# A change to a kernel

A Trainium2 kernel in raw Bass. Each change is traced through the code before it is run; then its result is given, and at the end why.

## The inputs

From the reference program:

~~~python
kernel_name = 'mk_gnn_ffn_d2_gnn_r16_f707b8'
~~~

The reference program's inputs, by name, type and shape:

~~~text
x: float32 [3125, 256]
src: int32 [100000]
dst: int32 [100000]
edge_attr_64: float32 [100000, 64]
L0_gnn_W1: float32 [320, 512]
L0_gnn_b1: float32 [512]
L0_gnn_W2: float32 [512, 256]
L0_gnn_b2: float32 [256]
L0_ffn_gate_w: float32 [256, 16]
L0_ffn_gate_b: float32 [16]
L0_ffn_w1: float32 [16, 256, 512]
L0_ffn_w2: float32 [16, 256, 512]
L0_ffn_w3: float32 [16, 512, 256]
L1_gnn_W: float32 [256, 256]
L1_gnn_b: float32 [256]
L1_ffn_attention_mask: float32 [8, 1, 1, 256]
L1_ffn_wr: float32 [256, 1]
L1_ffn_br: float32 [1]
L1_ffn_w1: float32 [256, 1024]
L1_ffn_b1: float32 [1024]
L1_ffn_w2: float32 [1024, 256]
L1_ffn_b2: float32 [256]
~~~

## The kernel

This version passes the check below. Parts that the changes do not touch are left out, as marked.

~~~python
from contextlib import ExitStack
import concourse.bass as bass
from concourse import mybir
ALU = mybir.AluOpType
ACT = mybir.ActivationFunctionType
AX = mybir.AxisListType
F32 = mybir.dt.float32
BF16 = mybir.dt.bfloat16
F16 = mybir.dt.float16
I32 = mybir.dt.int32
U32 = mybir.dt.uint32
N = 3125
NT = 25
D = 256
NE = 100000
E0 = 782
EL = NE - 127 * E0
EC = 784
CH = 782
SL = 1848
SLP = 1920
NSB = SLP // 128
# ... lines 23 to 25 left out
GE = 1024
NG = 98
NQ = NG + NT - 1
LASTROW = (NE - GE) // 8
PADS = NG * GE - NE
RA = 8
G_ALL = 24
DB = 6
NX = 16
HID = 512
# ... lines 36 to 51 left out
NCS = EC // 8
OHS = ((0, 9), (9, 18), (18, NT))
G0 = 4
HB = 28600
# ... lines 56 to 64 left out
ALL_PAIRS = [pr for p in PAIRS for pr in p]
NP_ = len(ALL_PAIRS)
TBANK = [7] * 10 + [7, 0, 1]
OBANK = [3] * 5 + [6] * 5 + [6, 2, 7]
# ... lines 69 to 76 stand in the diff
    def __init__(self, arena, at=0):
        self.arena, self.at = arena, at
    def __call__(self, shape, dt=F32):
        n = 1
        for s in shape:
            n *= s
        words = n if dt not in (BF16, F16) else (n + 1) // 2
        assert self.at + words <= HB, (self.at, words)
        v = self.arena[:, self.at:self.at + words]
        self.at += words
        if dt in (BF16, F16):
            v = v.bitcast(dt)[:, 0:n]
        elif dt != F32:
            v = v.bitcast(dt)
        if len(shape) == 2:
            v = v.rearrange("p (a b) -> p a b", b=shape[1])
        elif len(shape) == 3:
            v = v.rearrange("p (a b c) -> p a b c", b=shape[1], c=shape[2])
        return v
class Lane:
    def __init__(self, e):
        self.e, self.got, self.n, self.at = e, {}, {}, None
    def wait_ge(self, sem, val):
        if val > self.got.get(sem.name, 0):
            self.e.wait_ge(sem, val)
            self.got[sem.name] = val
    def done(self, ins, sem):
        ins.then_inc(sem, 1)
        self.n[sem.name] = self.n.get(sem.name, 0) + 1
        self.at = (sem, self.n[sem.name])
        return self.at
    def hold(self):
        if self.at:
            self.wait_ge(*self.at)
def bc(ap, axis, n):
    v = ap.unsqueeze(axis)
    shape = list(v.shape)
    shape[axis] = n
    return v.broadcast_to(shape)
def row(v):
    return v.rearrange("(a n) -> a n", a=1)
# ... lines 118 to 131 left out
def program(nc, x, src, dst, attr, gW1, gb1, gW2, gb2, gate_w, gate_b, ew1, ew2, ew3,
            cW, cb, amask, wr, br, fw1, fb1, fw2, fb2, out):
    ctx = ExitStack()
    with ctx:
        def sb(name, shape, dt=F32):
            return ctx.enter_context(nc.sbuf_tensor(name, shape, dt))
        def sem(name):
            return ctx.enter_context(nc.semaphore(name))
        def sems(name, n):
            return [sem(f"{name}{i}") for i in range(n)]
        PS = [ctx.enter_context(nc.psum_tensor(f"ps{i}", [128, 512], F32)) for i in range(8)]
        X = sb("X", [128, NT, D])
        XB = sb("XB", [128, NT, D])
        ident = sb("ident", [128, 128])
        iof = sb("iof", [128, 128])
        iop = sb("iop", [128, 1])
        tri = sb("tri", [128, 128])
        ones = sb("ones", [128, 128])
# ... lines 150 to 152 left out
        w1b = wka[:, 0:1024].rearrange("p (k n) -> p k n", k=2)
        w2g = wka[:, 1024:2048].rearrange("p (k n) -> p k n", k=4)
        f2 = wka[:, :].rearrange("p (k n) -> p k n", k=8)
        agg = wkb[:, 0:NT * 65].rearrange("p (t f) -> p t f", f=65)
        w1a = wkb[0:64, NT * 65:NT * 65 + HID]
        f1 = wkb[:, 0:2048].rearrange("p (k n) -> p k n", k=2)
        b1g = sb("b1g", [128, 4])
        b2g = sb("b2g", [128, D])
        gw = sb("gw", [128, 2, NX])
        gb = sb("gb", [128, NX])
        cWT = sb("cWT", [128, 2, D])
        cbr = sb("cbr", [128, D])
        wrr = sb("wrr", [128, D])
        brr = sb("brr", [128, 1])
        fb1c = sb("fb1c", [128, 8])
        fb2r = sb("fb2r", [128, D])
        CB = sb("CB", [128, SLP], BF16)
        BB = sb("BB", [128, SLP], BF16)
# ... lines 171 to 176 left out
        tok_in = sb("tok_in", [128, NS], U32)
        epsc = sb("epsc", [128, 1])
        neg1 = sb("neg1", [1, PADS], I32)
        io16 = sb("io16", [128, NX])
# ... lines 181 to 189 left out
        notfirst = sb("notfirst", [128, NX, NT], BF16)
        upto = sb("upto", [128, 128], BF16)
        onesb = sb("onesb", [128, 128], BF16)
        io64f = sb("io64f", [128, NS])
        ones16 = sb("ones16", [128, 128], F16)
# ... lines 195 to 203 stand in the diff
        cidx = sb("cidx", [128, NSB], U32)
        nod = sb("nod", [128, KT])
        spread = sb("spread", [128, KR])
        cnt42 = sb("cnt42", [128, KT])
        cnt128 = sb("cnt128", [128, NSB])
        yidx = sb("yidx", [128, KT], U32)
        tab = sb("tab", [128, 8, 15], I32)
        late = sb("late", [128, NR])
        slo = sb("slo", [128, EC], BF16)
        shi = sb("shi", [128, EC], BF16)
        cn = sb("cn", [128, NT])
        ei = sb("ei", [128, NS], I32)
        newx = sb("newx", [128, NS], I32)
        tok_out = sb("tok_out", [128, NS], U32)
        arena = sb("arena", [128, HB])
        xt_d = nc.dram_tensor("xt_scr", [NT * 128, D], F32).ap()
        y2_d = nc.dram_tensor("y2_scr", [NT * 256, D], F32).ap()
        a_d = nc.dram_tensor("a_scr", [SL * 75 * 128], F16).ap()
        xh_d = nc.dram_tensor("xh_scr", [NT * 128, D], F32).ap()
        x3_d = nc.dram_tensor("x3_scr", [NT * 128, D], F32).ap()
        y_d = nc.dram_tensor("y_scr", [NT * 128, 512], F16).ap()
# ... lines 225 to 241 stand in the diff
        tmp = ca([NQ])
        sp2 = ca([KR])
        carry = ca([2, 65])
        r1 = ca([DB, 512])
        drel = ca([NQ, 8], BF16)
        ring = ca([RA, 512])
        lo = ca([DB, 8, 65], BF16)
        Di = Cut(arena, ca.at)([GE], I32)
        Df = Cut(arena, ca.at + GE)([GE])
        oh = ca([DB * 2, 128, 4], BF16)
        ringb = ring.bitcast(BF16).rearrange("p a (r f two) -> p a r f two", two=2, f=64)
# ... lines 253 to 259 stand in the diff
        io16j = Cut(arena, TOP)([SLP], F16)
        counts = Cut(arena, TOP + SLP // 2)([SLP])
        ca = Cut(arena, TOP)
        Hg = ca([NSB, 128], I32)
        Dg = ca([NSB, 128], I32)
        Sg = ca([NSB, 128], I32)
        Cf = Dg.bitcast(F32)
        Bf = Sg.bitcast(F32)
        ca = Cut(arena, 10240)
        cWn = ca([2, D])
        weights_at = ca.at
        CT = ca([2, 512])
        XT1 = ca([2, 512])
        lg = ca([NT, NX])
        mx = ca([NT, 8])
        mi = ca([NT, 8], U32)
        HT = ca([2, 4, 512])
        mlp_end = ca.at
        part = Cut(arena, D + 3 * EC)([NT * 256])
        assert D + 3 * EC + NT * 256 <= 10240
# ... lines 280 to 284 left out
        ca = Cut(arena, mlp_end)
        idb = ca([NT, 2], BF16)
        M = ca([NX, NT, 2], BF16)
        inc = ca([NX, NT])
        place = ca([NX, NT, 2])
        full = ca([NX], I32)
        end = ca([NX])
        base = ca([NX])
        slot = ca([NT * 2])
        cmp = ca([NS, NX])
        iv = ca([2, NT * 2], I32)
# ... lines 296 to 299 left out
        assert ca.at <= TOP
        ca = Cut(arena, weights_at)
# ... lines 302 to 306 left out
        ca = Cut(arena)
# ... lines 308 to 322 left out
        ohb_end = ca2.at
        ohl = ca2([4 * 4, 128, 2], BF16)
        ohh = ca2([4 * 4, NT, 2], BF16)
        ev = Cut(arena, 6144)([NEV, 16, 128], F16)
        ca = Cut(arena)
        yv = ca([KT, 512], F16)
        yhl = ca([NT, 512], F16)
        ab = Cut(arena, HB - NAB * 640)([NAB, 1280], F16)
        assert HB - NAB * 640 + AB0 * 640 >= ohb_end
        gr = Cut(arena, ca.at)([RG * 2, 512])
        CT2 = ca([2, 2, 256])
        cz = ca([2, D])
        jk = ca([D])
        wsum = ca([NT])
        wm = ca([NT])
        ca = Cut(arena)
        XT3 = ca([2, 2, 512])
        HT3 = ca([8, 512])
        xg = ca([NR, D])
        ohr = ca([8, 128, 4], BF16)
        x3g = ca([NR, D])
        yz = ca([2, D])
        cmp3 = ca([15, NT], BF16)
        cand = ca([15], I32)
        cnt3 = ca([15])
        hit = ca([15])
        thr = ca([1], I32)
# ... lines 350 to 355 left out
        posi = ca([NT], I32)
        rlo = ca([32], BF16)
        rhi = ca([NT], I32)
        pl = ca([NT], I32)
        hi1 = ca([NT, NR], BF16)
        rid = ca([NT, 2 * NR], BF16)
        ids = ca([NR])
        gid = ca([NR], U32)
        sid = ca([NR], U32)
# ... lines 365 to 374 stand in the diff
        ld_yv = sems("ld_yv", NYV)
        st_xt = sem("st_xt")
        ld_e1, ld_e2, ld_e3 = sems("ld_e1_", NW), sems("ld_e2_", NW), sems("ld_e3_", NW)
        ld_xs = sems("ld_xs", 4)
# ... lines 379 to 381 left out
        st_x3, st_out, st_fin = sem("st_x3"), sem("st_out"), sem("st_fin")
        ld_xg = sems("ld_xg", len(GROUPS3))
        g_iota = sem("g_iota")
        (a_part, a_seg, a_cry, a_sum, a_sq, a_rs, a_xh0, a_xt, a_ct, a_ht, a_xh1, a_xt1, a_once, a_cols, a_xT, a_silu, a_adj,
         a_xn, a_yh, a_ct2, a_xh3, a_xt3, a_h3, a_scl) = (sem("a_" + n) for n in (
            "part", "seg", "cry", "sum", "sq", "rs", "xh0", "xt", "ct", "ht", "xh1", "xt1", "once", "cols", "xT", "silu", "adj",
            "xn", "yh", "ct2", "xh3", "xt3", "h3", "scl"))
        (v_own, v_once, v_pad, v_goff, v_cmp, v_drel, v_r1, v_oh, v_lo, v_agg, v_hp, v_ohl, v_x1, v_ag1, v_nm1, v_lg, v_ex,
         v_hid, v_yb, v_onehot, v_c2, v_ag2, v_nm2, v_yl, v_ev, v_x3, v_ag3, v_nm3, v_res, v_cnt3,
         v_y) = (sem("v_" + n) for n in (
            "own", "once", "pad", "goff", "cmp", "drel", "r1", "oh", "lo", "agg", "hp", "ohl", "x1", "ag1", "nm1", "lg", "ex",
            "hid", "yb", "onehot", "c2", "ag2", "nm2", "yl", "ev", "x3", "ag3", "nm3", "res", "cnt3",
            "y"))
        (p_once, p_drel, p_seg, p_part, p_deg, p_xt, p_tp, p_hid, p_out, p_gt, p_gm, p_xT, p_h1, p_h2, p_y,
         p_cols, p_adj, p_k, p_t3, p_conv, p_tot, p_xt3, p_h3, p_y3) = (sem("p_" + n) for n in (
            "once", "drel", "seg", "part", "deg", "xt", "tp", "hid", "out", "gt", "gm", "xT", "h1", "h2", "y",
            "cols", "adj", "k", "t3", "conv", "tot", "xt3", "h3", "y3"))
# ... lines 399 to 422 stand in the diff
                r = eng.value_load(goff[0:1, k:k + 1], min_val=0, max_val=LASTROW)
                eng.dma_start(ring[:, k % RA, :], attr_v[bass.ds(r, 128), :]).then_inc(ld_ring[k % RA], 16)
                if k in (8, 10):
                    d_, s_ = (dc_d, dst) if k == 8 else (sc_d, src)
                    eng.dma_start(d_[0:cut1].rearrange("(p c) -> p c", c=1408),
                                  s_[0:cut1].rearrange("(p c) -> p c", c=1408)).then_inc(st_dc, 16)
# ... lines 429 to 445 stand in the diff
                    eng.dma_start(cbr[:, :], row(cb).broadcast_to([128, D])).then_inc(ld_w1, 16)
                    eng.dma_start(wrr[:, :], wr.rearrange("d o -> o d").broadcast_to([128, D])).then_inc(ld_w1, 16)
                if k == 32:
                    eng.dma_start(brr[:, :], br.rearrange("(a n) -> a n", a=1).broadcast_to([128, 1])).then_inc(ld_w1, 16)
                    eng.dma_start(fb1c[:, :], fb1.rearrange("(c p) -> p c", p=128), allow_slow_non_contiguous=True).then_inc(ld_w1, 16)
                    eng.dma_start(fb2r[:, :], row(fb2).broadcast_to([128, D])).then_inc(ld_w1, 16)
                if k == 40:
                    e.wait_ge(g_iota, G_ALL)
                    for j in range(2):
                        eng.dma_start(y2_d[j * NT * 128 + N:(j + 1) * NT * 128, :], azf[0:NT * 128 - N, 0:D]).then_inc(st_zero, 16)
            e.wait_ge(v_agg, NGR)
            eng.dma_start(cWn, cW.rearrange("(k p) n -> p k n", p=128)).then_inc(ld_cw, 16)
# ... lines 458 to 461 left out
            def expert_weights(i):
                s, m = i % NW, lane_slot(i)
                e.wait_ge(v_once, V_EI)
                e.wait_ge(v_once, V_SLOT)
                e.wait_ge(p_h2, i - NW + 1)
                fresh = eng.value_load(newx[0:1, m:m + 1], min_val=0, max_val=1)
                with eng.If(fresh):
                    r = eng.value_load(ei[0:1, m:m + 1], min_val=0, max_val=NX - 1)
                    eng.dma_start(W1[:, s, :, :], ev1[:, bass.ds(r * 2, 2), :]).then_inc(ld_e1[s], 16)
                    r = eng.value_load(ei[0:1, m:m + 1], min_val=0, max_val=NX - 1)
                    eng.dma_start(W2[:, s, :, :], ev2[:, bass.ds(r * 2, 2), :]).then_inc(ld_e2[s], 16)
# ... lines 473 to 476 left out
                e.wait_ge(p_once, P_IDS)
                fresh = eng.value_load(newx[0:1, m:m + 1], min_val=0, max_val=1)
                with eng.If(fresh):
                    r = eng.value_load(ei[0:1, m:m + 1], min_val=0, max_val=NX - 1)
                    eng.dma_start(W3[:, s, :, :], ev3[:, bass.ds(r * 4, 4), :]).then_inc(ld_e3[s], 16)
# ... lines 482 to 519 left out
            def pairs_in(g):
# ... lines 521 to 523 left out
                e.wait_ge(st_zero, 32)
# ... lines 525 to 528 left out
                for j in range(2):
                    eng.dma_start(gr[:, 2 * (g % RG):2 * (g % RG) + b - a, j * D:(j + 1) * D],
# ... lines 531 to 554 left out
        def pool_program(eng):
            e = Lane(eng)
            def iota(ap, pattern, sem_, base=0, cm=0):
                eng.iota(ap, pattern=pattern, base=base, channel_multiplier=cm,
                         allow_small_or_imprecise_dtypes=True).then_inc(sem_, 1)
# ... lines 560 to 567 stand in the diff
            iota(ioj[:, :], [[128, NSB]], g_iota, cm=1)
            iota(nod[:, :], [[KR, KT]], g_iota, base=3, cm=1)
            iota(spread[:, :], [[1, KR]], g_iota, cm=-3)
            eng.memset(azf, 0.0).then_inc(g_iota, 1)
            iota(io16[:, :], [[1, NX]], g_iota)
            iota(io25[:, :], [[128, NT]], g_iota)
            iota(iob25[:, :], [[1, NT]], g_iota)
            iota(iob2[:, :, :], [[1, 128], [0, 2]], g_iota)
            iota(io64[:, :], [[128, NS]], g_iota)
            iota(iop1[:, :], [[0, 1]], g_iota, base=1, cm=1)
            iota(iotk[:, :, :], [[1, NT], [NT, 2]], g_iota)
            eng.memset(notfirst[:, :, 1:NT], 1.0).then_inc(g_iota, 1)
            eng.memset(notfirst[:, :, 0:1], 0.0).then_inc(g_iota, 1)
# ... lines 581 to 595 stand in the diff
                m = lane_slot(i)
                e.wait_ge(v_once, V_IDS)
                e.wait_ge(st_xt, 16 * NGR)
                e.wait_ge(p_xT, i - 3)
                eng.indirect_dma_start(xsb[:, i % 4, :], None, xt_d,
                                       bass.IndirectOffsetOnAxis(ap=tok_in[:, m:m + 1], axis=0)).then_inc(ld_xs[i % 4], 16)
            for i in range(4):
                tokens(i)
            for i in range(NS):
# ... lines 605 to 608 left out
                eng.indirect_dma_start(
                    y2_d, bass.IndirectOffsetOnAxis(ap=tok_out[:, m:m + 1], axis=0), yb[:, i % 4, :], None,
                    bounds_check=NT * 256 - 1, oob_is_err=False).then_inc(st_ys[i % 4], 16)
            for k in range(KT):
# ... lines 613 to 617 left out
                eng.indirect_dma_start(yv[0:KR, k, :], None, y_d[0:y_rows(k), :],
                                       bass.IndirectOffsetOnAxis(ap=yidx[0:KR, k:k + 1], axis=0)).then_inc(ld_yv[k % NYV], 16)
# ... lines 620 to 631 left out
            def pull(r, into, frm, sem_):
                e.wait_ge(v_once, V_GID)
                e.wait_ge(st_x3, 16 * 2 * NP_)
                e.wait_ge(p_k, KT * len(PASSES))
                eng.indirect_dma_start(into[:, r, :], None, frm,
                                       bass.IndirectOffsetOnAxis(ap=gid[:, r:r + 1], axis=0)).then_inc(sem_, 16)
# ... lines 638 to 642 left out
            for r in range(NR):
                e.wait_ge(v_y, r + 1)
                e.wait_ge(v_once, V_SID)
                e.wait_ge(st_out, 16 * (NP_ + 1))
                eng.indirect_dma_start(
                    out, bass.IndirectOffsetOnAxis(ap=sid[:, r:r + 1], axis=0), x3g[:, r, :], None,
# ... lines 649 to 665 stand in the diff
            def x_turned(t):
                e.wait_ge(p_xt, t + 1)
                eng.activation(XB[:, t, :], PS[7][:, 0:256], ACT.Identity).then_inc(a_xt, 1)
            def parts_out(*units):
                for u in units:
# ... lines 671 to 682 stand in the diff
                    if m == part_slot(2 * u + 1) + 1 and u % 4 != 2:
                        parts_out(*((u,) if u % 4 < 2 else (u - 1, u)))
                window = eng.value_load(hqi[0:1, m:m + 1], min_val=0, max_val=NT - 1)
                e.wait_ge(p_seg, m + 1)
                if m + 1 < NQ:
                    eng.activation(carry[:, m % 2, :], PS[4 + m % 3][:, 0:65], ACT.Identity,
                                   scale=keep[:, m + 1:m + 2]).then_inc(a_cry, 1)
                e.wait_ge(a_seg, m)
                eng.activation(agg[:, bass.ds(window, 1), :].rearrange("p a b -> p (a b)"), PS[4 + m % 3][:, 0:65],
                               ACT.Identity).then_inc(a_seg, 1)
                for t in range(2 * (m - SUM_AT), min(2 * (m - SUM_AT) + 2, NT)):
                    if t >= 0:
                        e.wait_ge(ld_x, 32)
                        eng.activation(XB[:, t, :], X[:, t, :], ACT.Identity, scale=1.0 / D,
                                       accum_out=mv[:, t, 0:1]).then_inc(a_sum, 1)
                for t in range(2 * (m - SQ_AT), min(2 * (m - SQ_AT) + 2, NT)):
                    if t >= 0:
                        e.wait_ge(v_once, V_NM0)
# ... lines 701 to 703 left out
                if m == SQ_AT + 13:
                    e.wait_ge(a_sq, NT)
                    eng.activation(rs[:, :], mv[:, :, 1], ACT.Sqrt, bias=epsc[:, 0:1], scale=1.0 / D).then_inc(a_rs, 1)
                if XT_AT - 1 <= m < XT_AT - 1 + NT:
                    e.wait_ge(v_once, V_SHIFT0)
                    normalize(m - XT_AT + 1, a_xh0)
            def turned(gi):
                if gi < NGR:
# ... lines 712 to 715 left out
                    eng.activation(CT[0:64, gi % 2, 0:n], PS[7][0:64, 0:n], ACT.Identity).then_inc(a_ct, 1)
            def gate_in(gi, c):
                if 0 <= gi < NGR:
# ... lines 719 to 722 left out
                    eng.activation(XT1[:, c, 0:n], PS[c][:, 0:n], ACT.Identity).then_inc(a_xt1, 1)
            def relu(gi, c):
                if gi < NGR:
                    n = 128 * len(GROUPS[gi])
                    e.wait_ge(v_hp, 4 * gi + c + 1)
                    eng.activation(HT[:, gi % 2, c, 0:n], HT[:, gi % 2, c, 0:n], ACT.Relu,
                                   bias=b1g[:, c:c + 1]).then_inc(a_ht, 1)
# ... lines 730 to 747 left out
            eng.activation(two_e[:, :, :], two_e[:, :, :], ACT.Exp).then_inc(a_once, 1)
            e.wait_ge(p_out, NT)
            e.wait_ge(p_hid, 4 * NGR)
            eng.dma_start(f1, fw1.rearrange("(k p) n -> p k n", p=128)).then_inc(ld_f, 16)
            eng.dma_start(f2, fw2.rearrange("(k p) n -> p k n", p=128)).then_inc(ld_f, 16)
            for h in range(2):
                to = (CB, BB)[h]
                for q in range(4):
                    n = min(512, SLP - 512 * q)
                    e.wait_ge(p_cols, 4 * h + q + 1)
                    eng.activation(to[:, 512 * q:512 * q + n], PS[4 + q % 2][:, 0:n], ACT.Identity).then_inc(a_cols, 1)
            e.wait_ge(p_once, P_CW)
            eng.activation(cWT[:, :, :], PS[7][:, :].rearrange("p (a b) -> p a b", b=256), ACT.Identity).then_inc(a_once, 1)
            def tokens_turned(i):
                e.wait_ge(p_xT, i + 1)
                e.wait_ge(p_h2, i - 1)
                eng.activation(xT[:, i % 2, :], PS[4][:, 0:256], ACT.Identity).then_inc(a_xT, 1)
            def adjacency(first, end):
                for h in range(2 * first, 2 * end):
# ... lines 767 to 770 left out
                    eng.activation(ev[0:75, m % NEV, 4 * (h % 4):4 * (h % 4) + 4, :],
                                   PS[ABANK[h % 3]][0:75, :].rearrange("p (s b) -> p s b", b=128),
                                   ACT.Identity).then_inc(a_adj, 1)
# ... lines 774 to 783 left out
            e.wait_ge(v_once, V_DEG)
            eng.activation(dinv[:, :], dinv[:, :], ACT.Sqrt).then_inc(a_once, 1)
            for gi, g in enumerate(COMB):
# ... lines 787 to 791 left out
                for t in g:
# ... lines 793 to 796 left out
                    eng.activation(yhl[:, t, 0:256], XB[:, t, :], ACT.Identity, scale=YS).then_inc(a_yh, 1)
            for q, pr in enumerate(ALL_PAIRS):
                a, b, n = pr[0], pr[-1] + 1, 128 * len(pr)
                for t in pr:
                    e.wait_ge(v_ev, t + 1)
                    eng.activation(XB[:, t, :], XB[:, t, :], ACT.Identity, scale=dinv[:, t:t + 1]).then_inc(a_scl, 1)
# ... lines 803 to 805 left out
                eng.activation(CT2[:, q % 2, :, 0:n], PS[TBANK[q]][:, :].rearrange("p (c n) -> p c n", c=2)[:, :, 0:n],
                               ACT.Identity).then_inc(a_ct2, 1)
# ... lines 808 to 813 left out
            def selected_turned(gi):
                n = 128 * len(GROUPS3[gi])
                for c in range(2):
# ... lines 817 to 819 left out
                    eng.activation(XT3[:, gi % 2, c, 0:n], PS[c][:, 0:n], ACT.Identity).then_inc(a_xt3, 1)
# ... lines 821 to 831 left out
        def vector_program(eng):
            e = Lane(eng)
            def own(ins):
                e.done(ins, v_own)
# ... lines 836 to 839 left out
                e.done(eng.bn_aggr(mv[:, t, :], st6[:, t, :]), sem_)
            def shift(a, b, sem_):
                e.hold()
# ... lines 843 to 902 stand in the diff
                own(eng.tensor_tensor(us1[:, :], cnt128[:, :], ioj[:, :], ALU.subtract))
                own(eng.tensor_scalar(sp2, spread[:, :], 0.0, None, ALU.is_ge))
                e.hold()
                own(eng.scalar_tensor_tensor(spread[:, :], spread[:, :], 2.0, sp2, ALU.is_le, ALU.mult))
                own(eng.tensor_scalar(n75[:, :], us1[:, :], 75.0, -75.0, ALU.mult, ALU.add))
                e.done(eng.tensor_scalar(cidx[:, :], cnt128[:, :], -1.0, None, ALU.add), v_once)
            def rows_of_y():
                e.wait_ge(p_once, P_ROW)
                own(eng.scalar_tensor_tensor(nod[0:KR, :], PS[2][0:KR, 0:KT], -3.0, nod[0:KR, :], ALU.mult, ALU.add))
                e.hold()
                e.done(eng.tensor_scalar(yidx[0:KR, :], nod[0:KR, :], float(NT * 128 - 1), None, ALU.min), v_once)
            def sources():
                e.wait_ge(ld_src, 32)
                own(eng.tensor_scalar(s1, srci, 7, None, ALU.logical_shift_right))
# ... lines 917 to 920 left out
            def rest_one(k):
                s, a = k % DB, k % RA
                e.wait_ge(ld_ring[k % RA], 16 * (k // RA + 1))
                e.wait_ge(ld_ring[(k + 1) % RA], 16 * ((k + 1) // RA + 1))
# ... lines 925 to 935 stand in the diff
                s = k % DB
                if k + 2 < NQ:
                    rest_one(k + 2)
                e.wait_ge(p_seg, k - DB + 2)
                e.done(eng.tensor_tensor(oh[:, 2 * s:2 * s + 4, :, :], bc(iob4[:, :, :], 1, 4),
                                         bc(drel[:, k:k + 2, :].rearrange("p k (g r) -> p (k g) r", r=4), 2, 128),
                                         ALU.is_equal), v_oh)
# ... lines 943 to 948 stand in the diff
                    e.done(eng.tensor_scalar(nm[:, :], mv[:, :, 0], -1.0, None, ALU.mult), v_once)
                if k == 36:
                    e.wait_ge(a_rs, 1)
                    e.hold()
# ... lines 953 to 961 stand in the diff
            e.wait_ge(a_seg, NQ)
            for g in GROUPS:
                a, b = g[0], g[-1] + 1
# ... lines 965 to 968 left out
                e.done(eng.tensor_tensor(agg[:, a:b, 0:64], agg[:, a:b, 0:64], bc(cn[:, a:b], 2, 64), ALU.mult), v_agg)
# ... lines 970 to 977 left out
            for gi in range(NGR + 2):
# ... lines 979 to 983 left out
                if 0 < gi <= NGR:
                    g = GROUPS[gi - 1]
                    e.wait_ge(ld_w0, 16 * 7)
                    for t in g:
                        e.wait_ge(a_xh0, t + 1)
                        own(eng.tensor_tensor(X[:, t, :], X[:, t, :], b2g[:, :], ALU.add))
# ... lines 990 to 999 left out
                if 0 <= gi - 2 < NGR:
                    g = GROUPS[gi - 2]
                    e.wait_ge(p_gm, g[-1] + 1)
                    e.done(eng.tensor_tensor(lg[:, g[0]:g[-1] + 1, :], PS[6][:, 0:NX * len(g)].rearrange("p (t x) -> p t x", x=NX),
                                             bc(gb[:, :], 1, len(g)), ALU.add), v_lg)
# ... lines 1005 to 1010 left out
                if gi == 3:
                    e.wait_ge(ld_DS, 16 * 2 * NSB)
# ... lines 1013 to 1029 left out
            e.wait_ge(p_once, P_POS)
# ... lines 1031 to 1077 left out
            e.wait_ge(p_once, P_IDS)
# ... lines 1079 to 1113 left out
            e.wait_ge(a_once, A_EXP)
# ... lines 1115 to 1143 left out
            e.wait_ge(a_once, A_DEG)
# ... lines 1145 to 1174 left out
            def conv_pair(q):
                pr = ALL_PAIRS[q]
                e.wait_ge(ld_w1, 16 * 5)
# ... lines 1178 to 1218 left out
            e.wait_ge(g_iota, G_ALL)
# ... lines 1220 to 1255 left out
            e.wait_ge(p_once, P_TWO)
# ... lines 1257 to 1278 left out
            own(eng.tensor_scalar(rhi, posi, 7, None, ALU.logical_shift_right))
            e.hold()
            for c in range(4):
                own(eng.tensor_tensor(ohr[:, 2 * c:2 * c + 2, :, :], bc(iob4[:, :, :], 1, 2),
                                      bc(rlo[:, 8 * c:8 * c + 8].rearrange("p (g r) -> p g r", r=4), 2, 128), ALU.is_equal))
            own(eng.tensor_tensor(hi1, bc(rhi, 2, NR), bc(io16[:, 0:NR], 1, NT), ALU.is_equal))
            e.hold()
            own(eng.tensor_scalar(rid[:, :, 0:NR], hi1, iop[:, 0:1], None, ALU.mult))
            e.done(eng.tensor_tensor(rid[:, :, NR:2 * NR], hi1, bc(iob25[:, :], 2, NR), ALU.mult), v_once)
            e.wait_ge(p_once, P_RID)
# ... lines 1289 to 1292 left out
            e.done(eng.tensor_copy(gid, ids), v_once)
            own(eng.tensor_scalar(late[:, :], late[:, :], float(KEEP), 100000.0, ALU.is_ge, ALU.mult))
            e.hold()
            e.done(eng.tensor_tensor(sid, ids, late[:, :], ALU.add), v_once)
# ... lines 1297 to 1308 left out
                    e.wait_ge(ld_xg[gi], 32 * len(g))
                    e.hold()
                    e.done(eng.scalar_tensor_tensor(x3g[:, r, :], yz[:, r % 2, :], wg[:, r:r + 1], x3g[:, r, :],
                                                    ALU.mult, ALU.add), v_y)
# ... lines 1313 to 1335 stand in the diff
                e.wait_ge(a_xt, t)
                e.wait_ge(v_goff, 1)
                eng.transpose(PS[7][:, 0:128], XB[:, t, 0:128], ident[:, :])
                eng.transpose(PS[7][:, 128:256], XB[:, t, 128:256], ident[:, :]).then_inc(p_xt, 1)
            def x_part(h):
                u, i = h // 2, h % 2
                g, c = GROUPS[u // 4], u % 4
                e.wait_ge(v_once, V_YIDX)
                e.wait_ge(ld_w0, 16 * 7)
                e.wait_ge(a_xt, g[-1] + 1)
                e.wait_ge(a_part, u - 3)
                ins = eng.matmul(PS[c][:, 0:128 * len(g)], w1b[:, i, c * 128:(c + 1) * 128],
# ... lines 1348 to 1350 left out
            for m in range(NQ):
                z, s, k = PS[4 + m % 3], m % DB, m // 2
# ... lines 1353 to 1355 left out
                for r in range(8):
                    hot = oh[:, 2 * s + r // 4, :, r % 4]
                    eng.matmul(z[:, 0:65], hot, lo[:, s, r, :], start=(r == 0), stop=False)
                    e.wait_ge(v_r1, k + 1)
                    eng.matmul(z[:, 0:64], hot, r1b[:, s, r, :, 1], start=False, stop=False)
                    e.wait_ge(ld_ring[m % RA], 16 * (m // RA + 1))
                    ins = eng.matmul(z[:, 0:64], hot, ringb[:, m % RA, r, :, 1], start=False, stop=(m == 0 and r == 7))
                if m:
# ... lines 1364 to 1370 stand in the diff
                    eng.matmul(PS[2][0:KR, 0:KT], spread[0:42, :], cnt42[0:42, :], start=True, stop=True).then_inc(p_once, 1)
                if XT_AT <= m < XT_AT + NT:
                    x_turned(m - XT_AT)
                for h in range(8 * NGR):
                    if m == part_slot(h):
                        x_part(h)
            def turn(bank, tiles, src_of, parts, sem_):
                for j, t in enumerate(tiles):
                    ins = eng.transpose(PS[bank][0:parts, j * 128:(j + 1) * 128], src_of(t), ident[:, :])
# ... lines 1380 to 1390 left out
            def hidden(gi, c):
                if gi < NGR:
# ... lines 1393 to 1396 left out
                    eng.matmul(PS[3 + c % 2][:, 0:n], w1a[:, c * 128:(c + 1) * 128], CT[0:64, s, 0:n], start=True,
                               stop=True).then_inc(p_hid, 1)
            turned(0)
            for gi in range(NGR + 2):
# ... lines 1401 to 1406 left out
                if 0 < gi <= NGR:
                    g, s = GROUPS[gi - 1], (gi - 1) % 2
                    for j, t in enumerate(g):
                        z = PS[2 + 3 * (t % 2)][:, 0:256]
                        e.wait_ge(v_x1, t - 1)
                        for c in range(4):
                            e.wait_ge(a_ht, 4 * (gi - 1) + c + 1)
                            ins = eng.matmul(z, HT[:, s, c, j * 128:(j + 1) * 128], w2g[:, c, :], start=(c == 0), stop=(c == 3))
# ... lines 1415 to 1434 left out
            e.wait_ge(v_once, V_M)
# ... lines 1436 to 1438 left out
            ins.then_inc(p_once, 1)
            e.wait_ge(v_once, V_COLS)
# ... lines 1441 to 1448 left out
            e.wait_ge(ld_cw, 16)
# ... lines 1450 to 1454 left out
            ins.then_inc(p_once, 1)
            for q, (a, b) in enumerate(OHS):
                e.wait_ge(v_once, (V_SLOT, V_SLOT1, V_SLOT2)[q])
# ... lines 1458 to 1462 left out
            ins.then_inc(p_once, 1)
            def tokens_turned(i):
# ... lines 1465 to 1468 left out
                eng.transpose(PS[4][:, 128:256], xsb[:, i % 4, 128:256], ident[:, :]).then_inc(p_xT, 1)
            def adjacency(first, end):
                for g in range(first, end):
                    e.wait_ge(a_once, A_CW)
# ... lines 1473 to 1576 left out
            def total(r):
# ... lines 1578 to 1580 left out
                eng.matmul(PS[5][:, 0:n], ones[:, :], cnt3[:, 0:n], start=True, stop=True).then_inc(p_tot, 1)
            for r in range(9):
                total(r)
            e.wait_ge(v_once, V_TWO)
            eng.matmul(PS[5][:, 0:2 * NT], tri[:, :], two, start=True, stop=True)
            eng.matmul(PS[6][:, 0:2 * NT], ones[:, :], two, start=True, stop=True).then_inc(p_once, 1)
            e.wait_ge(v_once, V_RID)
# ... lines 1588 to 1590 left out
            ins.then_inc(p_once, 1)
            def selected_turned(gi):
                g = GROUPS3[gi]
                e.wait_ge(a_ct2, NP_)
                e.wait_ge(ld_f, 32)
# ... lines 1596 to 1602 left out
            for gi, g in enumerate(GROUPS3):
# ... lines 1604 to 1613 left out
                for j, r in enumerate(g):
                    z = PS[(5, 6, 2, 7)[r % 4]][:, 0:256]
                    e.wait_ge(v_y, r - 3)
                    e.wait_ge(v_once, V_SID)
# ... lines 1618 to 1647 left out
~~~

## The check

Each version is built for the chip and then run in the instruction-level simulator with its race detector on. The run must end, and the outputs must be finite and agree with the reference within bounds. A version can fail by a data race, a semaphore race, a deadlock, NaN or inf, wrong values, a read of memory that it has not written, or a refusal by the build. The simulator fills memory that was never written with NaN and refuses most reads of bytes that still belong to an earlier tile.

## Change 1, to the kernel above

~~~diff
--- before.py
+++ after.py
@@ -69,8 +69,8 @@
 RS1 = 1
 RS2 = RS1 + NGR
 RS3 = RS2 + len(COMB)
-(V_CST, V_STA, V_DF, V_NM0, V_IDX, V_YIDX, V_SHIFT0, V_COLS, V_M, V_SLOT, V_SLOT1, V_SLOT2, V_EI, V_IDS, V_DEG, V_DINV, V_TWO, V_RID,
- V_GID, V_SID) = range(1, 21)
+(V_CST, V_DF, V_NM0, V_IDX, V_YIDX, V_SHIFT0, V_COLS, V_M, V_SLOT, V_SLOT1, V_SLOT2, V_EI, V_IDS, V_DEG, V_DINV, V_TWO, V_RID,
+ V_GID, V_SID) = range(1, 20)
 P_STA, P_CNT, P_ROW, P_POS, P_CW, P_IDS, P_TWO, P_RID = range(1, 9)
 A_CNT, A_EXP, A_CW, A_DEG = range(1, 5)
 class Cut:
@@ -195,9 +195,9 @@
         padt = sb("padt", [1, 128], I32)
         gf = sb("gf", [128, 1], I32)
         gst = sb("gst", [128, 1])
-        cf = sb("cf", [128, 7], I32)
-        cst = sb("cst", [128, 7])
-        ioc = sb("ioc", [128, 7])
+        cf = sb("cf", [128, 8], I32)
+        cst = sb("cst", [128, 8])
+        ioc = sb("ioc", [128, 8])
         ioj = sb("ioj", [128, NSB])
         us1 = sb("us1", [128, NSB])
         n75 = sb("n75", [128, NSB])
@@ -225,17 +225,15 @@
         dc_d = nc.dram_tensor("dc_scr", [CH * 128], I32).ap()
         sc_d = nc.dram_tensor("sc_scr", [CH * 128], I32).ap()
         cnt_d = nc.dram_tensor("cnt_scr", [SLP], F32).ap()
-        dp_d = nc.dram_tensor("dp_scr", [NG * GE], I32).ap()
         ca = Cut(arena)
         azf = ca([D])
         srci, s1, s2 = (ca([EC], I32) for _ in range(3))
-        flags = ca([7, SLP], F16)
+        flags = ca([5, SLP], F16)
         ioq = ca([NQ])
         cmpg = ca([NQ])
-        gq = ca([1])
-        gpi = ca([1], U32)
-        hp128 = ca([1])
         hq = ca([NQ])
+        h128 = ca([NQ])
+        sel = ca([NQ])
         hqi = ca([NQ], I32)
         keep = ca([NQ])
         goff = ca([NQ], I32)
@@ -253,7 +251,7 @@
         r1b = r1.bitcast(BF16).rearrange("p a (r f two) -> p a r f two", two=2, f=64)
         ringf = ring.rearrange("p a (r f) -> p a r f", f=64)
         r1f = r1.rearrange("p a (r f) -> p a r f", f=64)
-        Dr = Df[0:NQ, :].rearrange("q (p r) -> q r p", r=8)
+        Dr = Df[0:NG, :].rearrange("g (p r) -> g r p", r=8)
         attr_v = attr.rearrange("(a r) f -> a (r f)", r=8)
         TOP = HB - 3 * SLP
         assert ca.at <= TOP
@@ -365,10 +363,9 @@
         wg = ca([NR])
         p3 = pos3.rearrange("p a b -> p (a b)")
         assert ca.at <= KT * 256 + NT * 256
-        ld_gf, ld_cf, ld_src, ld_w0, ld_w1, ld_f, ld_cw, ld_x = (
-            sem("ld_" + n) for n in ("gf", "cf", "src", "w0", "w1", "f", "cw", "x"))
-        st_dp, st_dc, st_zero, st_cnt, ld_cnt, ld_D, ld_DS = (
-            sem(n) for n in ("st_dp", "st_dc", "st_zero", "st_cnt", "ld_cnt", "ld_D", "ld_DS"))
+        ld_src, ld_w0, ld_w1, ld_f, ld_cw, ld_x = (sem("ld_" + n) for n in ("src", "w0", "w1", "f", "cw", "x"))
+        st_dc, st_zero, st_cnt, ld_cnt, ld_D, ld_DS = (
+            sem(n) for n in ("st_dc", "st_zero", "st_cnt", "ld_cnt", "ld_D", "ld_DS"))
         ld_ring = sems("ld_ring", RA)
         st_A = sems("st_A", NEV)
         st_y = sems("st_y", NSY)
@@ -399,24 +396,14 @@
         def sync_program(eng):
             e = Lane(eng)
             cut0 = (NG - 1) * GE
+            eng.dma_start(Di[0:NG - 1, :], dst[0:cut0].rearrange("(p c) -> p c", c=GE)).then_inc(ld_D, 16)
+            eng.dma_start(Di[NG - 1:NG, PADS:GE], row(dst[cut0:NE])).then_inc(ld_D, 16)
             e.wait_ge(v_pad, 1)
-            eng.dma_start(gf[1:NG - 1, :], dst[GE:cut0].rearrange("(g c) -> g c", c=GE)[:, 0:1],
-                          allow_slow_non_contiguous=True).then_inc(ld_gf, 16)
-            eng.dma_start(gf[NG - 1:NG, :], row(dst[cut0:cut0 + 1])).then_inc(ld_gf, 16)
-            eng.dma_start(dp_d[0:cut0].rearrange("(p c) -> p c", c=GE),
-                          dst[0:cut0].rearrange("(p c) -> p c", c=GE)).then_inc(st_dp, 16)
-            eng.dma_start(row(dp_d[cut0 + PADS:NG * GE]), row(dst[cut0:NE])).then_inc(st_dp, 16)
+            eng.dma_start(cf[NG - 1:NG, 0:6], dst[NE - 768:NE].rearrange("(a j c) -> a j c", a=1, c=128)[:, :, 768 - NE + cut0],
+                          allow_slow_non_contiguous=True).then_inc(ld_D, 16)
             e.wait_ge(g_iota, 1)
-            eng.dma_start(row(dp_d[cut0:cut0 + PADS]), neg1[:, :]).then_inc(st_dp, 16)
-            e.wait_ge(v_pad, 2)
-            for k in range(6):
-                eng.dma_start(cf[:, k:k + 1], dst[k * 16384:(k + 1) * 16384].rearrange("(p c) -> p c", c=128)[:, 0:1],
-                              allow_slow_non_contiguous=True).then_inc(ld_cf, 16)
-            eng.dma_start(cf[0:13, 6:7], dst[6 * 16384:6 * 16384 + 13 * 128].rearrange("(p c) -> p c", c=128)[:, 0:1],
-                          allow_slow_non_contiguous=True).then_inc(ld_cf, 16)
-            eng.dma_start(cf[13:14, 6:7], row(dst[781 * 128:781 * 128 + 1])).then_inc(ld_cf, 16)
+            eng.dma_start(Di[NG - 1:NG, 0:PADS], neg1[:, :]).then_inc(ld_D, 16)
             e.wait_ge(v_goff, 1)
-            e.wait_ge(ld_D, 16)
             cut1 = (CH - 1) * 128
             for k in range(NQ):
                 e.wait_ge(p_seg, k - RA + 1)
@@ -429,17 +416,31 @@
                     eng.dma_start(row(d_[cut1:NE]), row(s_[cut1:NE])).then_inc(st_dc, 16)
                     e.wait_ge(g_iota, 7)
                     eng.dma_start(row(d_[NE:CH * 128]), padt[:, 0:CH * 128 - NE]).then_inc(st_dc, 16)
-                if k == 12:
+                if k == 13:
+                    eng.dma_start(w1a, gW1[0:64, :]).then_inc(ld_w0, 16)
+                if k == 14:
+                    eng.dma_start(w1b, gW1[64:320, :].rearrange("(k p) n -> p k n", p=128)).then_inc(ld_w0, 16)
+                if k == 15:
+                    eng.dma_start(w2g, gW2.rearrange("(k p) n -> p k n", p=128)).then_inc(ld_w0, 16)
+                if k == 16:
+                    eng.dma_start(b1g[:, :], gb1.rearrange("(c p) -> p c", p=128), allow_slow_non_contiguous=True).then_inc(ld_w0, 16)
+                if k == 17:
+                    eng.dma_start(b2g[:, :], row(gb2).broadcast_to([128, D])).then_inc(ld_w0, 16)
+                if k == 18:
+                    eng.dma_start(gw[:, :, :], gate_w.rearrange("(k p) n -> p k n", p=128)).then_inc(ld_w0, 16)
+                if k == 19:
+                    eng.dma_start(gb[:, :], row(gate_b).broadcast_to([128, NX])).then_inc(ld_w0, 16)
+                if k == 21:
                     e.wait_ge(a_once, A_CNT)
                     eng.dma_start(row(cnt_d), counts[0:1, :]).then_inc(st_cnt, 16)
-                if k == 15:
+                if k == 24:
                     e.wait_ge(st_cnt, 16)
                     eng.dma_start(cnt128[:, :], cnt_d.rearrange("(k p) -> p k", p=128),
                                   allow_slow_non_contiguous=True).then_inc(ld_cnt, 16)
                     eng.dma_start(cnt42[0:42, :], cnt_d[0:SL].rearrange("(k s) -> s k", s=42),
                                   allow_slow_non_contiguous=True).then_inc(ld_cnt, 16)
-                if k == 24:
-                    e.wait_ge(v_pad, 3)
+                if k == 26:
+                    e.wait_ge(v_pad, 2)
                     eng.dma_start(srci[0:127, 0:E0], src[0:127 * E0].rearrange("(p c) -> p c", c=E0)).then_inc(ld_src, 16)
                     eng.dma_start(srci[127:128, 0:EL], src[127 * E0:NE].rearrange("(p c) -> p c", c=EL)).then_inc(ld_src, 16)
                 if k == 30:
@@ -560,8 +561,8 @@
             eng.memset(neg1[:, :], -1).then_inc(g_iota, 1)
             iota(iop[:, :], [[0, 1]], g_iota, cm=1)
             iota(ioq, [[1, NQ]], g_iota)
+            iota(ioc[:, :], [[1, 8]], g_iota, cm=8)
             iota(iof[:, :], [[1, 128]], g_iota)
-            iota(ioc[:, :], [[128, 7]], g_iota, cm=1)
             iota(io16j, [[1, SLP]], g_iota)
             eng.memset(padt[:, :], PADNODE).then_inc(g_iota, 1)
             iota(iob4[:, :, :], [[1, 128], [0, 4]], g_iota)
@@ -581,15 +582,11 @@
             iota(tab[:, 7, :], [[1, 15]], g_iota, base=1)
             iota(late[:, :], [[128, NR]], g_iota, cm=1)
             eng.memset(onesb[:, :], 1.0).then_inc(g_iota, 1)
-            e.wait_ge(v_once, V_STA)
-            e.wait_ge(st_dp, 48)
-            eng.indirect_dma_start(Di[0:NQ, :], None, dp_d.rearrange("(g c) -> g c", c=GE),
-                                   bass.IndirectOffsetOnAxis(ap=gpi[0:NQ, 0:1], axis=0)).then_inc(ld_D, 16)
             e.wait_ge(v_once, V_IDX)
             e.wait_ge(st_dc, 96)
             for into, frm in ((Dg, dc_d), (Sg, sc_d)):
                 for k in range(NSB):
-                    e.wait_ge(p_seg, 3 * (k + NSB * (into is Sg)))
+                    e.wait_ge(p_seg, 30 + 3 * (k + NSB * (into is Sg)))
                     eng.indirect_dma_start(into[:, k, :], None, frm.rearrange("(i c) -> i c", c=128),
                                            bass.IndirectOffsetOnAxis(ap=cidx[:, k:k + 1], axis=0)).then_inc(ld_DS, 16)
             def tokens(i):
@@ -649,17 +646,9 @@
                     bounds_check=N - 1, oob_is_err=False).then_inc(st_fin, 16)
         def scalar_program(eng):
             e = Lane(eng)
-            e.wait_ge(ld_D, 16)
             eng.dma_start(X[:, 0:NT - 1, :], x[0:(NT - 1) * 128, :].rearrange("(t p) d -> p t d", p=128)).then_inc(ld_x, 16)
-            e.wait_ge(v_pad, 4)
+            e.wait_ge(v_pad, 3)
             eng.dma_start(X[0:N - (NT - 1) * 128, NT - 1, :], x[(NT - 1) * 128:N, :]).then_inc(ld_x, 16)
-            eng.dma_start(w1a, gW1[0:64, :]).then_inc(ld_w0, 16)
-            eng.dma_start(w1b, gW1[64:320, :].rearrange("(k p) n -> p k n", p=128)).then_inc(ld_w0, 16)
-            eng.dma_start(w2g, gW2.rearrange("(k p) n -> p k n", p=128)).then_inc(ld_w0, 16)
-            eng.dma_start(b1g[:, :], gb1.rearrange("(c p) -> p c", p=128), allow_slow_non_contiguous=True).then_inc(ld_w0, 16)
-            eng.dma_start(b2g[:, :], row(gb2).broadcast_to([128, D])).then_inc(ld_w0, 16)
-            eng.dma_start(gw[:, :, :], gate_w.rearrange("(k p) n -> p k n", p=128)).then_inc(ld_w0, 16)
-            eng.dma_start(gb[:, :], row(gate_b).broadcast_to([128, NX])).then_inc(ld_w0, 16)
             def normalize(t, sem_):
                 eng.activation(XB[:, t, :], X[:, t, :], ACT.Identity, bias=nm[:, t:t + 1],
                                scale=rs[:, t:t + 1]).then_inc(sem_, 1)
@@ -671,12 +660,13 @@
                     e.wait_ge(p_part, units[-1] + 1)
                     e.wait_ge(a_xt, GROUPS[u // 4][-1] + 1)
                     eng.activation(part_of(u // 4, u % 4), PS[u % 4][:, 0:128 * len(GROUPS[u // 4])], ACT.Identity).then_inc(a_part, 1)
-            e.wait_ge(p_once, P_CNT)
-            for q in range(4):
-                ins = eng.activation(counts[0:1, 480 * q:480 * q + 480], PS[q][0:1, 0:480], ACT.Identity)
-            ins.then_inc(a_once, 1)
             e.wait_ge(v_goff, 2)
             for m in range(NQ):
+                if m == 13:
+                    e.wait_ge(p_once, P_CNT)
+                    for q in range(4):
+                        ins = eng.activation(counts[0:1, 480 * q:480 * q + 480], PS[q][0:1, 0:480], ACT.Identity)
+                    ins.then_inc(a_once, 1)
                 if XT_AT + 1 <= m < XT_AT + 1 + NT:
                     x_turned(m - XT_AT - 1)
                 for u in range(4 * NGR):
@@ -843,60 +833,53 @@
                 own(eng.reciprocal(rs[:, a:b], rs[:, a:b]))
                 e.hold()
                 e.done(eng.scalar_tensor_tensor(nm[:, a:b], mv[:, a:b, 0], -1.0, rs[:, a:b], ALU.mult, ALU.mult), sem_)
-            e.done(eng.memset(gf[:, :], 0), v_pad)
             e.done(eng.memset(cf[:, :], PADNODE), v_pad)
             e.done(eng.memset(srci[:, EL:EC], PADNODE), v_pad)
             e.done(eng.memset(X[:, NT - 1, :], 0.0), v_pad)
             own(eng.memset(ones[:, :], 1.0))
             own(eng.memset(ones16[:, :], 1.0))
             own(eng.memset(epsc[:, :], LNEPS))
-            e.wait_ge(g_iota, 3)
-            e.wait_ge(ld_gf, 32)
-            e.hold()
-            own(eng.memset(gf[0:1, :], 0))
-            e.hold()
-            own(eng.tensor_scalar(gf[:, :], gf[:, :], 7, None, ALU.logical_shift_right))
+            own(eng.memset(keep[:, 0:1], 0.0))
+            for s in range(DB):
+                own(eng.memset(lo[:, s, :, 64:65], 1.0))
+            e.wait_ge(g_iota, 5)
+            own(eng.tensor_scalar(ident[:, :], iof[:, :], iop[:, 0:1], None, ALU.is_equal))
+            e.wait_ge(ld_D, 64)
+            own(eng.tensor_copy(cf[0:NG - 1, :], Di[0:NG - 1, :].rearrange("g (j c) -> g j c", c=128)[:, :, 0]))
+            e.hold()
+            own(eng.memset(cf[0:1, 0:1], 0))
+            e.hold()
+            own(eng.tensor_scalar(gf[:, :], cf[:, 0:1], 7, None, ALU.logical_shift_right))
             e.hold()
             own(eng.tensor_tensor(gst[:, :], gf[:, :], iop[:, :], ALU.add))
             e.hold()
             e.done(eng.tensor_scalar(cmpg[0:NG, :], ioq[0:NG, :], gst[0:NG, 0:1], None, ALU.is_ge), v_cmp)
-            e.wait_ge(g_iota, 4)
-            own(eng.tensor_scalar(ident[:, :], iof[:, :], iop[:, 0:1], None, ALU.is_equal))
             own(eng.tensor_scalar(tri[:, :], iof[:, :], iop[:, 0:1], None, ALU.is_gt))
             own(eng.tensor_scalar(upto[:, :], iof[:, :], iop[:, 0:1], -1.0, ALU.is_le, ALU.mult))
             e.done(eng.tensor_scalar(padc[:, :], iop[:, :], float(N - (NT - 1) * 128), None, ALU.is_ge), v_once)
             e.wait_ge(p_once, P_STA)
-            own(eng.tensor_scalar(gq[0:NQ, :], PS[6][0:NQ, 0:1], -1.0, None, ALU.add))
-            e.hold()
-            own(eng.tensor_copy(gpi[0:NQ, :], gq[0:NQ, :]))
-            e.done(eng.scalar_tensor_tensor(hp128[0:NQ, :], iop[0:NQ, :], 1.0, gq[0:NQ, :], ALU.mult, ALU.subtract), v_once)
             own(eng.tensor_scalar(tmp, PS[7][:, 0:NQ], -1.0, None, ALU.add))
             e.hold()
             e.done(eng.tensor_scalar(goff, tmp, 128.0, float(LASTROW), ALU.mult, ALU.min), v_goff)
+            own(eng.tensor_scalar(sel[0:NG, :], tmp[0:NG, :], iop[0:NG, 0:1], None, ALU.is_equal))
+            e.done(eng.tensor_copy(Df[0:NG, :], Di[0:NG, :]), v_once)
             own(eng.tensor_tensor(hq, ioq, tmp, ALU.subtract))
             e.hold()
-            own(eng.tensor_scalar(hp128[0:NQ, :], hp128[0:NQ, :], 128.0, None, ALU.mult))
             own(eng.tensor_tensor(keep[:, 1:NQ], hq[:, 1:NQ], hq[:, 0:NQ - 1], ALU.is_equal))
-            own(eng.memset(keep[:, 0:1], 0.0))
             e.done(eng.tensor_copy(hqi, hq), v_goff)
-            e.wait_ge(ld_cf, 128)
-            e.hold()
-            own(eng.memset(cf[0:1, 0:1], 0))
-            e.hold()
+            own(eng.tensor_scalar(h128, hq, 128.0, None, ALU.mult))
             own(eng.tensor_scalar(cf[:, :], cf[:, :], 2731, None, ALU.mult))
             e.hold()
             own(eng.tensor_scalar(cf[:, :], cf[:, :], 13, None, ALU.logical_shift_right))
             e.hold()
-            e.wait_ge(g_iota, 6)
             own(eng.tensor_tensor(cst[:, :], cf[:, :], ioc[:, :], ALU.add))
             e.hold()
-            for k in range(7):
-                if k == 3:
-                    e.wait_ge(ld_D, 16)
-                    e.done(eng.tensor_scalar(Df[0:NQ, :], Di[0:NQ, :], hp128[0:NQ, 0:1], None, ALU.subtract), v_once)
-                e.done(eng.tensor_scalar(flags[:, k, :], io16j, cst[:, k:k + 1], None, ALU.is_ge), v_cmp)
-            for s in range(DB):
-                own(eng.memset(lo[:, s, :, 64:65], 1.0))
+            def chunks_begun(k):
+                e.wait_ge(g_iota, 6)
+                e.wait_ge(p_seg, k // 5)
+                e.done(eng.tensor_scalar(flags[0:NG, k % 5, :], io16j[0:NG, :], cst[0:NG, k:k + 1], None, ALU.is_ge), v_cmp)
+            for k in range(3):
+                chunks_begun(k)
             def columns_one():
                 e.wait_ge(g_iota, G_ALL)
                 e.wait_ge(ld_cnt, 32)
@@ -925,11 +908,13 @@
                 e.wait_ge(p_seg, k - DB + 2)
                 e.done(eng.tensor_tensor(r1f[:, s:s + 2, :, :], ringf[:, a:a + 2, :, :], ringb[:, a:a + 2, :, :, 1],
                                          ALU.subtract), v_r1)
-            rest_one(0)
             for hf in range(2):
                 e.wait_ge(p_drel, hf + 1)
-                e.done(eng.tensor_copy(drel[:, :, 4 * hf:4 * hf + 4],
-                                       PS[4 + hf][:, 0:4 * NQ].rearrange("p (r q) -> p q r", q=NQ)), v_drel)
+                e.hold()
+                e.done(eng.tensor_tensor(drel[:, :, 4 * hf:4 * hf + 4],
+                                         PS[4 + hf][:, 0:4 * NQ].rearrange("p (r q) -> p q r", q=NQ), bc(h128, 2, 4),
+                                         ALU.subtract), v_drel)
+            rest_one(0)
             e.wait_ge(g_iota, 8)
             e.wait_ge(v_drel, 2)
             for k in range(0, NQ, 2):
@@ -943,6 +928,8 @@
                 e.wait_ge(v_r1, k // 2 + 1)
                 e.done(eng.tensor_tensor(lo[:, s:s + 2, :, 0:64], r1f[:, s:s + 2, :, :], r1b[:, s:s + 2, :, :, 1],
                                          ALU.subtract), v_lo)
+                if k < 10:
+                    chunks_begun(3 + k // 2)
                 if k == 18:
                     e.wait_ge(a_sum, NT)
                     e.hold()
@@ -953,9 +940,9 @@
                     own(eng.reciprocal(rs[:, :], rs[:, :]))
                     e.hold()
                     e.done(eng.tensor_tensor(nm[:, :], nm[:, :], rs[:, :], ALU.mult), v_once)
-                if k == 20:
+                if k == 28:
                     columns_one()
-                if k == 26:
+                if k == 34:
                     rows_of_y()
                 if k == 36:
                     sources()
@@ -1313,23 +1300,20 @@
         def tensor_program(eng):
             e = Lane(eng)
             e.wait_ge(v_cmp, 1)
-            eng.matmul(PS[6][0:NQ, 0:1], cmpg[0:NG, :], ones[0:NG, 0:1], start=True, stop=True)
             eng.matmul(PS[7][:, 0:NQ], ones[0:NG, :], cmpg[0:NG, :], start=True, stop=True).then_inc(p_once, 1)
+            e.wait_ge(v_once, V_DF)
+            for hf in range(2):
+                for r in range(4):
+                    ins = eng.matmul(PS[4 + hf][:, r * NQ:(r + 1) * NQ], Dr[:, 4 * hf + r, :], sel[0:NG, :], start=True, stop=True)
+                ins.then_inc(p_drel, 1)
             def chunks_of_slots(k):
                 e.wait_ge(v_cmp, k + 2)
                 for q in range(4):
-                    ins = eng.matmul(PS[q][0:1, 0:480], ones16[:, 0:1], flags[:, k, 480 * q:480 * q + 480],
-                                     start=(k == 0), stop=(k == 6))
-                if k == 6:
+                    ins = eng.matmul(PS[q][0:1, 0:480], ones16[0:NG, 0:1], flags[0:NG, k % 5, 480 * q:480 * q + 480],
+                                     start=(k == 0), stop=(k == 7))
+                if k == 7:
                     ins.then_inc(p_once, 1)
             for k in range(3):
-                chunks_of_slots(k)
-            e.wait_ge(v_once, V_DF)
-            for hf in range(2):
-                for r in range(4):
-                    ins = eng.transpose(PS[4 + hf][:, r * NQ:(r + 1) * NQ], Dr[:, 4 * hf + r, :], ident[0:NQ, 0:NQ])
-                ins.then_inc(p_drel, 1)
-            for k in range(3, 7):
                 chunks_of_slots(k)
             def x_turned(t):
                 e.wait_ge(a_xh0, t + 1)
@@ -1364,7 +1348,9 @@
                     e.wait_ge(a_cry, m)
                     ins = eng.matmul(z[:, 0:65], ident[:, :], carry[:, (m - 1) % 2, :], start=False, stop=True)
                 ins.then_inc(p_seg, 1)
-                if m == 21:
+                if m % 2 and 3 <= m < 13:
+                    chunks_of_slots(m // 2 + 2)
+                if m == 29:
                     e.wait_ge(v_once, V_IDX)
                     e.wait_ge(ld_cnt, 32)
                     e.wait_ge(a_once, A_CNT)
~~~

### Trace

1. Hunks in order.
- V_ constants: V_STA dropped, the rest shift down by one.
- cf, cst, ioc widen to 8 columns.
- Arena: dp_d goes; flags goes from 7 to 5 rows; gq, gpi, hp128 go; h128 and sel come; Dr views 98 rows.
- Semaphores ld_gf, ld_cf, st_dp go.
- Sync: loads Di and cf row 97 directly on ld_D; weight loads spread over k = 13..19; count stores and loads move to k = 21, 24.
- GpSimd: ioc moves before iof with a new pattern; the indirect gather goes; chunk gathers wait 30 p_seg later.
- Scalar: weight loads leave; the counts copy moves to m = 13.
- Vector: new set-up chain, `chunks_begun`, subtraction of h128, moved `columns_one` and `rows_of_y`.
- Tensor: sel matmuls into PS[4], PS[5]; flag matmuls interleaved; P_ROW matmul at m = 29.

2. Constants. Vector `v_once` increments run padc = 1, Df copy = 2, then nm (k = 18) = 3, columns (k = 28) = 4, yidx (k = 34) = 5. These equal V_CST, V_DF, V_NM0, V_IDX, V_YIDX. The numbering matches.

3. Is the input Di complete? NG·GE = 100352, PADS = 352, cut0 = 99328. Rows 0..96 are loaded whole; row 97 gets 672 values at 352:1024 and neg1 at 0:352. With the cf load that makes four DMAs, so `e.wait_ge(ld_D, 64)` counts all. Column 768−100000+99328 = 96 of dst[99232:] is element 99328+128j, j = 0..5, the last being 99968. The source and cf[97:98, 0:6] are both [1, 6].

4. Is the cf memset ordered before both later writers? Sync waits `v_pad, 1` before its load, and Vector's copy to cf[0:97] follows ld_D at 64, which includes that load. The partitions of copy and load are disjoint. `e.hold()` stands before the memset of cf[0:1,0:1] and before gf. Ordered.

5. g_iota order: neg1 1, iop 2, ioq 3, ioc 4, iof 5, io16j 6, padt 7, iob4 8. Waits of 5, 6, 7 and 8 name the right fills. ioc is 8p+j, which is the chunk index for partition p and column j; row 97 ends with chunks 782, 783 holding PADNODE. Pad rows above 97 are now left out. PADNODE's value is not printed; the old gather by cidx, with 782 rows, would have been given indices past dc_d if pads had been counted, so no change in counts follows from the printed lines.

6. drel path. tmp[g, q] is the group of window step q; sel is 1 where it equals g. Each matmul picks one Df row per window step, and h128 is subtracted afterwards. Four outputs of 122 columns take 488 of 512 fp32 in a bank, each from a single start matmul, so cleared bits harm no data. h128 is written well before the p_drel wait and a hold precedes its read. VectorE takes one PSUM input here, which is legal. Di and Df lie beneath oh, whose first write follows `v_drel, 2`, hence p_drel 2.

7. The flags ring. Vector makes k = 0..2 up front, then 3..7 at loop k = 0, 2, 4, 6, 8. PE eats 0..2 up front, then 3..7 at m = 3, 5, 7, 9, 11. Slot reuse: k = 5, 6, 7 write slots 0, 1, 2 after `p_seg, 1`, which follows PE's chunks 0..2. PE at m = 11 needs v_cmp 9, made at Vector k = 8, which needs only p_seg 6 through `rest_one(10)` at most. No cycle.

8. Counts. P_CNT comes at PE m = 11; Scalar takes it at m = 13; Sync at k = 21 needs A_CNT and has needed only p_seg 14. Vector k = 28 makes V_IDX; PE m = 29 takes it, and the k = 34 wait for P_ROW follows. GpSimd's last wait is 30+3·29 = 117, under 122. v_pad is now cf 1, srci 2, X 3, and its waits agree. The seven ld_w0 loads still give 16·7.

9. Arena layout. azf takes 0..256 and srci, s1, s2 (784 each) end at 2608. flags used to take 7·960 = 6720 words, to 9328. It now takes 4800, to 7408. Then come, 122 words each: ioq 7408, cmpg 7530, hq 7652, h128 7774, sel 7896, hqi 8018, keep 8140, goff 8262, tmp 8384, ending at 8506; then sp2 (KR words), carry (130) and r1.

10. Who else lives there? `part = Cut(arena, D + 3 * EC)([NT * 256])` covers 2608..9008. Its assert only compares 9008 with 10240. Before, 9008 < 9328, so part lay wholly over flags, dead by then. Now hqi, keep and goff lie wholly inside part's reservation. Does anything keep them apart in time?

11. Scalar writes part by `eng.activation(part_of(u // 4, u % 4), PS[u % 4]...)` inside `for m in range(NQ)`. The units total 4·128·25 = 12800 elements; in two-byte form that is exactly 6400 words, the whole reservation. part_of's body and part_slot are left out, but a reservation of this exact size points to full use. The same loop reads `hqi[0:1, m:m + 1]` up to m = 121 and `keep[:, m + 1:m + 2]` up to m = 120, Sync reads `goff[0:1, k:k + 1]` to k = 121, and PE reads carry to m = 121.

12. Middle trip, at the m of a unit from the last quarter of part (offset 4800 and up is 7408 and up). Scalar's part write waits for p_part and a_xt only. Sync's value_load of a later goff word waits for p_seg k−7, with nothing naming a_part. PE's next carry read, and Vector's r1 writes if the unit reaches that far, have no wait on that part write either: Vector waits for p_seg and ring loads. Accesses of the same words by different queues thus stand unordered, and goff's, hqi's and keep's later words would be replaced. Could every unit land below 7408? 4800 words hold only 9600 two-byte elements, under the 12800 needed, unless some units live elsewhere, which the printed lines do not show.

13. Could all late reads precede the top units? Every unit's output is issued at some m below NQ, and Scalar reads hqi for its own m after that point in the same trip. Only a very late layout could dodge this for goff, and carry would still be live.

14. Ranking. The data path, counters and flags ring all trace clean. The overlap of part with hqi, keep, goff, carry and possibly r1 is the fault expected. Its first sign should be an unordered access pair across Scalar and Sync, PE or Vector; garbage windows or row numbers and wrong values would follow behind it. The unseen part_of leaves some doubt.

Verdict before the run: it fails with a data race (chance of passing: 14 in 100).

### Result

The version failed with a data race.

~~~text
RaceCondition: Single-core race (core 0)
READ(arena) without proper synchronization with prior op WRITE(arena) which is Activation instruction #332, but this READ is only synchronized with Activation instructions through #329.
Prior Instruction I-10854 : ACT Activation wait:S[a_xt]>=24 out=[dt.float32@arena_set+7728:[[28600, 128], [1, 512]]] in=[dt.float32@ps0_set:[[512, 128], [1, 512]], 0, 1, 0] func=ActivationFunctionType.Identity  update:S[a_part]++1
Current Instruction I-10856 : ACT TensorLoad out=[R[Activation_tmp_load_arena_10855]] in=[dt.int32@arena_set+8120:[[28600, 1], [1, 1]]] 
~~~

## Trying a fix

Steps 10 and 11 found this fault. ACT's write at arena word 7728, 512 words long (I-10854, `a_part`), ends at 8240 and covers word 8120. That word is `hqi[0:1, 102:103]`, since `hqi` starts at 8018, and I-10856 loads it. The short `flags` moved `hqi`, `keep` and `goff` under `part`.

~~~diff
--- before.py
+++ after.py
@@ -230,4 +230,5 @@
         srci, s1, s2 = (ca([EC], I32) for _ in range(3))
         flags = ca([5, SLP], F16)
+        ca = Cut(arena, 9087)
         ioq = ca([NQ])
         cmpg = ca([NQ])
@@ -275,5 +276,5 @@
         mlp_end = ca.at
         part = Cut(arena, D + 3 * EC)([NT * 256])
-        assert D + 3 * EC + NT * 256 <= 10240
+        assert D + 3 * EC + NT * 256 <= 9087
         def part_of(g, c):
             n = 128 * len(GROUPS[g])
~~~

`part` ends at 9008 and the step tables now start at 9087, so no unit reaches them. With nine tables of 122 words, `hqi`, `keep`, `goff`, `tmp`, `sp2` and all that follows return to their addresses in the passing kernel, and the total stays under `TOP`. The five rows of `flags` stay under `part`, but PE reads them before it makes any part. The remaining risk is a second fault in the late steps, which the first one hid. Chance of passing: 85 in 100.

The patched version passed the check.

The run confirms the placement: the message is gone and no second fault shows, but the patched version was not run on a chip. The patch cures the fault. It gives up only the words between `flags` and 9087 that the shorter `flags` had freed, and keeps the rest of the change. That no unit reaches the tables rests partly on the left-out `part_of`. Nothing printed asserts that `flags` ends below 9087.

## Why change 1 failed

The rule comes from the code: two views that hold different data and share words of the arena must not be live together. Before the change the seven rows of `flags` ended at 9328, above the 9008 where `part` ends, so the long-lived vectors lay clear of it; the assert against 10240 did not protect them. A chip would be harmed too (not run), because later windows are read from words that floats have replaced.

The trace in hindsight. The verdict was right, and steps 9, 10 and 13 decided it: the addresses, the `part` overlap, and the `hqi` read after the unit's write in the same trip.

Step 11, "in two-byte form that is exactly 6400 words, the whole reservation": the message shows float32, 512 words per unit, so all units together need 12800 words and the reservation holds half. The two-byte form was a guess about the left-out `part_of`.

Step 14, "Its first sign should be an unordered access pair across Scalar and Sync, PE or Vector": both accesses are on ACT.

The result settles that a unit lands above word 7408. Clashes with `goff`, `carry` or `r1` stay unshown. The patched version places all three above `part`.

To carry over. When a change shrinks a buffer in a bump-allocated arena, recompute the address of every later buffer and compare its lifetime with each view cut at a fixed offset, since an assert that holds that view's end only below some other fixed number does not protect the buffers that slid beneath it.
